# A change to a kernel

A Trainium2 kernel in Tile. Each change is traced through the code before it is run; then its result is given, and at the end why.

## The kernel

This version passes the check below. Parts that the changes do not touch are left out, as marked.

~~~python
from contextlib import ExitStack
import concourse.bass as bass
import concourse.tile as tile
from concourse import mybir
from concourse._compat import with_exitstack
F32 = mybir.dt.float32
I32 = mybir.dt.int32
U32 = mybir.dt.uint32
AF = mybir.ActivationFunctionType
ALU = mybir.AluOpType
AX = mybir.AxisListType
PSUM = bass.MemoryType.PSUM
B, D, C, NH, DH, KC = 4, 256, 1024, 16, 64, 4
HP = NH // 2
TC, TH = 32, 16
TP = 2 * TC
NE, NF = 8, 512
P = 128
CLIP = 5.0
SAFE = 4.99
SILU_MIN = -0.28
LN_EPS = 1e-5
NORM_EPS = 1e-12
GATE_MIN = 0.25
_C = {}
_at = 0
for _name, _w in (
    ("ident", P), ("iota8", NE), ("mask", HP * DH), ("sel", TH * P), ("zw", P + TH - 1), ("bones", 2),
):
    _C[_name] = (_at, _at + _w)
    _at += _w
C_COLS = _at
C_SHORT = P + NE
def by_batch(outside, rows):
    for h in range(2):
        for b in range(B):
            n, m = (h * B + b) * TH, (b * 2 + h) * TH
            yield outside[n : n + TH], rows[m : m + TH]
def modulation(tc, a, modt, run):
    nc = tc.nc
    CA, GA, CB, GB = 1, 2, 4, 5
    n = P // (B * run)
    with tc.tile_pool(name="m_sb", bufs=1) as mp, tc.tile_pool(
        name="m_ps", bufs=2, space=PSUM
    ) as mps:
        wmod = mp.tile([P, 2, 6 * D], F32, name="wmod")
        nc.scalar.dma_start(wmod, a["wmod"])
        cT = mp.tile([P, 2, B], F32, name="cT")
        nc.sync.dma_start(cT, a["cT"])
        scT = mp.tile([P, 2, B], F32, name="scT")
        nc.scalar.activation(scT, cT, AF.Silu)
        scB = mp.tile([P, 2, n, B, run], F32, name="scB")
        for dc in range(2):
            for x in range(n):
                nc.vector.tensor_copy(
                    scB[:, dc, x], scT[:, dc].unsqueeze(2).to_broadcast([P, B, run])
                )
        modf = modt.rearrange("p m d -> p (m d)")
        for g in range(3):
            ps = mps.tile([P, 512], F32, name="ps_mod")
            for dc in range(2):
                nc.tensor.matmul(
                    ps,
                    lhsT=scB[:, dc].rearrange("p h b t -> p (h b t)"),
                    rhs=wmod[:, dc, g * 512 : (g + 1) * 512],
                    start=(dc == 0),
                    stop=(dc == 1),
                )
            nc.scalar.copy(modf[:, g * 512 : (g + 1) * 512], ps)
        for m in (CA, CB):
            nc.vector.tensor_scalar_add(modt[:, m], modt[:, m], 1.0)
        for m in (GA, GB):
            sgn = mp.tile([P, D], F32, name=f"sgn{m}")
            nc.vector.tensor_scalar(sgn, modt[:, m], 0.0, 2.0, ALU.is_ge, ALU.mult)
            mag = mp.tile([P, D], F32, name=f"mag{m}")
            nc.vector.tensor_scalar(mag, modt[:, m], -1.0, None, ALU.mult)
            nc.vector.tensor_tensor(mag, mag, modt[:, m], ALU.max)
            nc.vector.tensor_scalar_max(mag, mag, GATE_MIN)
            nc.vector.scalar_tensor_tensor(
                modt[:, m], sgn, -1.0, mag, op0=ALU.add, op1=ALU.mult
            )
def layernorm(nc, modt, eps):
    def norm_mod(pool, x, shift, scale, name, eng=None):
        eng = eng or nc.vector
        st = pool.tile([P, 6], F32, name=f"{name}_st")
        nc.vector.bn_stats(st, x)
        mv = pool.tile([P, 2], F32, name=f"{name}_mv")
        nc.vector.bn_aggr(mv, st)
        rs = pool.tile([P, 1], F32, name=f"{name}_rs")
        nc.scalar.activation(rs, mv[:, 1:2], AF.Sqrt, bias=eps)
        nc.vector.reciprocal(rs, rs)
        h = pool.tile([P, D], F32, name=f"{name}_h")
        nc.vector.tensor_scalar(h, x, mv[:, 0:1], rs, ALU.subtract, ALU.mult)
        eng.tensor_tensor(h, h, modt[:, scale], ALU.mult)
        eng.tensor_tensor(h, h, modt[:, shift], ALU.add)
        return h
    return norm_mod
@with_exitstack
def adaln_block(ctx: ExitStack, tc: tile.TileContext, a: dict, out: bass.AP):
    nc = tc.nc
    nch = a["x"].shape[0]
    x1_dram = nc.dram_tensor("x1_scratch", [nch, P, D], F32, kind="Internal").ap()
    cst = ctx.enter_context(tc.tile_pool(name="cst", bufs=1))
    consts = cst.tile([P, C_SHORT], F32, name="consts")
    nc.sync.dma_start(consts, a["consts"][:, :C_SHORT])
    con = {k: consts[:, lo:hi] for k, (lo, hi) in _C.items() if hi <= C_SHORT}
    ones = cst.tile([P, P], F32, name="ones")
    nc.vector.memset(ones, 1.0)
    eps = cst.tile([P, 1], F32, name="eps")
    nc.vector.memset(eps, LN_EPS)
    modt = cst.tile([P, 6, D], F32, name="modt")
    modulation(tc, a, modt, TC)
    norm_mod = layernorm(nc, modt, eps)
    n_safe = cst.tile([1, 1], I32, name="n_safe")
    chunks(tc, a, nch, con, ones, norm_mod, modt, x1_dram, n_safe)
    experts(tc, a, nch, con, norm_mod, modt, x1_dram, out)
    safe = nc.values_load(n_safe, min_val=0, max_val=P)
    with tc.If(safe < P):
        steps(tc, a, nch, ones[0:1], eps, x1_dram)
        experts(tc, a, nch, con, norm_mod, modt, x1_dram, out)
@with_exitstack
def chunks(ctx, tc, a, nch, con, ones, norm_mod, modt, x1_dram, n_safe):
    nc = tc.nc
    SA, CA, GA = 0, 1, 2
    ident = con["ident"]
    npair = nch // 2
    wp = ctx.enter_context(tc.tile_pool(name="c_w", bufs=1))
    bp = ctx.enter_context(tc.tile_pool(name="c_buf", bufs=1))
    s1 = ctx.enter_context(tc.tile_pool(name="c_one", bufs=1))
    s2 = ctx.enter_context(tc.tile_pool(name="c_two", bufs=2))
    s3 = ctx.enter_context(tc.tile_pool(name="c_thr", bufs=3))
    ps_c = ctx.enter_context(tc.tile_pool(name="c_psc", bufs=3, space=PSUM))
    ps_s = ctx.enter_context(tc.tile_pool(name="c_pss", bufs=1, space=PSUM))
    ps_g = ctx.enter_context(tc.tile_pool(name="c_psg", bufs=3, space=PSUM))
    def weight(name, shape, eng):
        t = wp.tile(list(shape), F32, name=f"w_{name}")
        eng.dma_start(t, a[name])
        return t
    w_ab = weight("w_ab", (P, 2, 2 * NH), nc.sync).rearrange("x c (s h p) -> x c p s h", s=2, p=2)
    b_ab = weight("b_ab", (1, 2 * NH), nc.sync).rearrange("o (s h p) -> o p s h", s=2, p=2)
    conv = weight("conv", (P, 3, HP, KC + 1), nc.sync)
    w_o = weight("w_o", (P, HP // 2, 2, D), nc.scalar)
    b_gt = wp.tile([P, 2, HP // 2], F32, name="b_gt")
    for p in range(2):
        nc.sync.dma_start(b_gt[:, p], a["b_g"][0, p].rearrange("(h q) -> q h", q=P))
    bias = wp.tile([1, 2, 2, 2, HP, 2], F32, name="bias")
    for p in range(2):
        for par in range(2):
            nc.vector.tensor_copy(
                bias[:, p, :, par], b_ab[:, p].unsqueeze(3).to_broadcast([1, 2, HP, 2])
            )
    QC, KK, VC = 0, 1, 2
    S = bp.tile([P, 2, 2, HP, DH], F32, name="S")
    nc.gpsimd.memset(S, 0.0)
    eye = bp.tile([P, TC, TC], F32, name="eye")
    nc.gpsimd.memset(eye, 0.0)
    diag = lambda z: z.rearrange("p t s -> p (t s)")[:, 0 : TC * TC : TC + 1]
    nc.gpsimd.memset(diag(eye), 1.0)
    zero = bp.tile([P, TC], F32, name="zero")
    nc.gpsimd.memset(zero, 0.0)
    T_all = bp.tile([P, 2, TH * (TC + 1)], F32, name="T")
    nc.gpsimd.memset(T_all, 0.0)
    T = T_all.rearrange("p x y -> p (x y)")[:, : TC * TC].rearrange("p (s t) -> p s t", t=TC)
    T_blocks = T_all[:, :, : TH * TC].rearrange("p x (s t) -> p x s t", t=TC)
    T_diag = T_all.rearrange("p x y -> p (x y)")[:, : TC * TC : TC + 1]
    hT = [bp.tile([P, 2, B, KC - 1 + TP], F32, name=f"hT{i}") for i in range(2)]
    nc.gpsimd.memset(hT[0][:, :, :, : KC - 1], 0.0)
    worst = bp.tile([P, nch * 4], F32, name="worst")
    carry = [bp.tile([P, 2, HP // 2, 4], F32, name=f"carry{bh}") for bh in range(2)]
    for bh in range(2):
        nc.gpsimd.memset(carry[bh], 0.0)
    quads = [(b2, p, slice((2 * b2 + p) * 32, (2 * b2 + p) * 32 + 32)) for b2 in range(2) for p in range(2)]
    half_p = lambda p: slice(p * 64, p * 64 + 64)
    def after(ins, first):
        tc.add_manual_dep(
            ins.ins,
            first.ins.name,
            mybir.DependencyInfo(mybir.DependencyClass.NoSync, mybir.DependencyReason.DATA),
            reason="the first in a bank clears it",
        )
    x_of = {}
    def load_x(c):
        x_of[c] = s3.tile([P, D], F32, name="x", bufs=6)
        for there, here in by_batch(a["x"][c], x_of[c]):
            nc.sync.dma_start(here, there)
    def pre(g, r):
        h_t = hT[g % 2]
        if g > 0:
            nc.gpsimd.tensor_copy(h_t[:, :, :, : KC - 1], hT[1 - g % 2][:, :, :, TP:])
        r["x"] = []
        for par in range(2):
            x = x_of.pop(2 * g + par)
            h = norm_mod(s1, x, SA, CA, "ln1", nc.gpsimd)
            ps = ps_g.tile([P, 2, B, TC], F32, name="ps_h", tag="g")
            for dc in range(2):
                nc.tensor.transpose(
                    ps[:, dc].rearrange("p b t -> p (b t)"), h[:, dc * P : (dc + 1) * P], ident
                )
            t0 = KC - 1 + par * TC
            for dc in range(2):
                nc.scalar.copy(h_t[:, dc, :, t0 : t0 + TC], ps[:, dc])
            r["x"].append(x)
        for c in range(2 * g + 2, min(2 * g + 4, nch)):
            load_x(c)
        yield 3.0
        ps = ps_g.tile([P, 2, 2, HP, 2], F32, name="ps_ab", tag="g")
        for b2, p, q in quads:
            nc.tensor.matmul(
                ps[q].rearrange("p s x h b -> p (s x h b)"),
                lhsT=ones[0:1, 0:32],
                rhs=bias[:, p].rearrange("o s x h b -> o (s x h b)"),
                start=True,
                stop=False,
                skip_group_check=True,
            )
        for par in range(2):
# ... lines 217 to 227 left out
        ab_r = s1.tile([P, 2, 32], F32, name="ab_r")
        nc.scalar.activation(
            ab_r.rearrange("p s n -> p (s n)"), ps.rearrange("p s x h b -> p (s x h b)"), AF.Sigmoid
        )
        ab = s1.tile([P, 2, TC], F32, name="ab")
        nc.vector.transpose(ab.rearrange("p s t -> p (s t)"), ab_r.rearrange("p s n -> p (s n)"))
        al, be = ab[:, 0], ab[:, 1]
        arep = s1.tile([P, TC, TC], F32, name="arep")
        nc.gpsimd.tensor_copy(arep, al.unsqueeze(1).to_broadcast([P, TC, TC]))
        nc.gpsimd.memset(arep[:, :, 0], 0.0)
        gam = s1.tile([P, TC, TC], F32, name="gam")
# ... lines 239 to 241 left out
        kq = s2.tile([P, 2, HP, B, TP], F32, name="kq")
        v = s2.tile([P, HP, B, TP], F32, name="v")
        gate = s2.tile([P, 2, HP // 2, 2, 2, TP], F32, name="gate")
        r["v"], r["gate"] = v, gate
        def project(w, x, hp, o):
            ps = ps_g.tile([P, B, KC - 1 + TP], F32, name="ps_q", tag="g")
            for dc in range(2):
                nc.tensor.matmul(
                    ps, lhsT=w[:, dc], rhs=h_t[:, dc], start=(dc == 0), stop=(dc == 1)
                )
            taps = conv[:, x, hp]
            nc.scalar.activation(
                o, ps[:, :, 0:TP], AF.Identity, scale=taps[:, 0:1], bias=taps[:, KC : KC + 1]
            )
            for j in range(1, KC):
                nc.vector.scalar_tensor_tensor(
                    o, ps[:, :, j : j + TP], taps[:, j : j + 1], o, op0=ALU.mult, op1=ALU.add
                )
        def silu(z, hp):
            f = z[:, hp - 1 : hp + 1].rearrange("p h b t -> p (h b t)")
            nc.scalar.activation(f, f, AF.Silu)
        def others():
            for hp in range(HP):
                w = s3.tile([P, 2, 2, P], F32, name="w_qv", bufs=2)
                for x, i in ((QC, 0), (VC, 1)):
                    nc.sync.dma_start(w[:, :, i], a["w_qkv"][:, :, x, hp])
                wg = s3.tile([P, 2, P], F32, name="w_gt", bufs=2)
                h4, p = hp // 2, hp % 2
                nc.sync.dma_start(wg, a["w_g"][:, :, p, h4 * P : (h4 + 1) * P])
                project(w[:, :, 0], QC, hp, kq[:, 1, hp])
                yield
                project(w[:, :, 1], VC, hp, v[:, hp])
                ps = ps_g.tile([P, 2, 2, TP], F32, name="ps_gt", tag="g")
# ... lines 275 to 282 left out
                nc.scalar.activation(
                    gate[:, :, h4, :, p], ps, AF.Silu, bias=b_gt[:, p, h4 : h4 + 1]
                )
                if hp % 2:
                    silu(kq[:, 1], hp)
                    silu(v, hp)
                yield
        for hp in range(HP):
            w = s3.tile([P, 2, P], F32, name="w_k", bufs=2)
# ... lines 292 to 295 left out
            yield 1.4
        def gram(w):
            for bh in range(2):
                ps = ps_g.tile([P, 2, HP, TC], F32, name="ps_kk", tag="g")
                for par in range(2):
                    ts = slice(par * TC, par * TC + TC)
                    for hp in range(HP):
                        for b2, p, q in quads:
                            b = 2 * bh + b2
                            nc.tensor.matmul(
                                ps[q, par, hp],
                                lhsT=kq[half_p(p), 0, hp, b, ts],
                                rhs=kq[half_p(p), w, hp, b, ts],
                                start=True,
                                stop=True,
                            )
                yield bh, ps
        by_bh = lambda z: z.rearrange("p (x h b) t -> p b x h t", x=2, h=HP)
        kk_r = s1.tile([P, 32, TC], F32, name="kk_r")
        for bh, ps in gram(0):
            nc.scalar.copy(by_bh(kk_r)[:, bh], ps)
        kk = s1.tile([P, TC, TC], F32, name="kk")
        nc.vector.transpose(kk, kk_r.rearrange("p n t -> p t n"))
        nrm = s1.tile([P, TC], F32, name="nrm")
        nc.vector.tensor_scalar_max(nrm, diag(kk), NORM_EPS**2)
        nc.scalar.activation(nrm, nrm, AF.Sqrt)
        rk = s1.tile([P, TC], F32, name="rk")
        nc.vector.reciprocal(rk, nrm)
        w_t = s1.tile([P, TC], F32, name="w_t")
        nc.vector.tensor_tensor(w_t, be, rk, ALU.mult)
        wr = s1.tile([P, TC], F32, name="wr")
        nc.vector.tensor_tensor(wr, w_t, rk, ALU.mult)
        spread = s2.tile([P, 3, TC], F32, name="spread")
# ... lines 329 to 333 left out
        for b2, p, q in quads:
# ... lines 335 to 338 left out
        blocks = lambda z: [z[:, x * TH : (x + 1) * TH, x * TH : (x + 1) * TH] for x in range(2)]
        A = s1.tile([P, 2, TH, TH], F32, name="A")
# ... lines 341 to 349 left out
        dec = s2.tile([P, 32, TC], F32, name="dec")
        nc.vector.transpose(dec.rearrange("p n t -> p t n"), gam.rearrange("p s t -> p t s"))
        kd = s1.tile([P, 32, TC], F32, name="kd", tag="arep")
# ... lines 353 to 355 left out
        for t in range(1, TH):
            prod = s1.tile([P, 2, t, t], F32, name="prod", padded_shape=[P, 2, TH, TH])
# ... lines 358 to 367 left out
        kend = [s3.tile([P, 2, HP, DH], F32, name="kend") for _ in range(2)]
        kmax = s1.tile([P, 2, 2, HP], F32, name="kmax")
        def rows_of_k(par):
            ts = slice(par * TC, par * TC + TC)
            for bh in range(2):
                ps = ps_g.tile([P, HP, DH], F32, name="ps_kt", tag="g")
# ... lines 374 to 387 left out
        Tt = s2.tile([P, 32, TC], F32, name="Tt")
        nc.vector.transpose(Tt.rearrange("p n t -> p t n"), T.rearrange("p s t -> p t s"))
        Tn = s1.tile([P, 32, TH], F32, name="Tn", tag="A")
        nc.vector.transpose(Tn.rearrange("p n s -> p s n"), T[:, 0:TH])
        r_r = s1.tile([P, 32], F32, name="r_r")
        nc.vector.transpose(r_r, rk)
        Tr = s1.tile([P, 32, TH], F32, name="Tr")
# ... lines 395 to 399 left out
        ps = ps_g.tile([P, 32, TH], F32, name="ps_t1", tag="g")
# ... lines 401 to 403 left out
        low = s1.tile([P, 32, TH], F32, name="low", tag="prod")
# ... lines 405 to 408 left out
        ps = ps_g.tile([P, 32, TH], F32, name="ps_t2", tag="g")
# ... lines 410 to 414 left out
        for b2, p, q in quads:
# ... lines 416 to 419 left out
        ksum = s2.tile([P, 2, 2, 2, HP], F32, name="ksum")
# ... lines 421 to 424 left out
        def scaled(w):
            for par in range(2):
                ts = slice(par * TC, par * TC + TC)
                sc = s1.tile([P, HP, 2, 2, TC], F32, name="sc", tag=("kk", "arep")[par])
# ... lines 429 to 439 left out
                if w == 1:
                    last = s3.tile([P, HP, 2, 2], F32, name="last")
                    nc.gpsimd.tensor_copy(last, sc[:, :, :, :, TC - 1])
                    r["last"].append(last)
        for _ in rest:
            yield 1.4
        for bh, ps in gram(1):
# ... lines 447 to 450 left out
        r["kq"], r["Tt"], r["dec"], r["kend"], r["ksum"] = kq, Tt, dec, kend, ksum
    def chain(g, r):
        for par in range(2):
            yield from chunk(g, par, r)
            yield
    def chunk(g, par, r):
        ts = slice(par * TC, par * TC + TC)
        kq, v, Tt, dec = r["kq"], r["v"], r["Tt"], r["dec"]
        aR = s1.tile([P, 2, HP // 2, P], F32, name="aR")
        src = a_dram[g, par * 16 : par * 16 + 16].rearrange(
            "(h x b) q t -> x b h (q t)", h=HP // 2, x=2
        )
# ... lines 463 to 465 left out
        yT = s1.tile([P, HP // 2, 2, 2, 2, TC], F32, name="yT")
        for bh in range(2):
            n_of = lambda hp: par * 16 + hp * 2 + bh
            ps_z = ps_c.tile([P, HP, DH], F32, name="ps_z", tag="c")
# ... lines 470 to 494 left out
            z = s2.tile([P, HP, DH], F32, name="z")
            nc.scalar.copy(z, ps_z)
            ps_u = ps_c.tile([P, HP, DH], F32, name="ps_u", tag="c")
# ... lines 498 to 502 left out
            u = s2.tile([P, HP, DH], F32, name="u")
            nc.scalar.copy(u, ps_u)
            ps_o = ps_c.tile([P, HP, DH], F32, name="ps_o", tag="c")
# ... lines 506 to 529 left out
            for b2 in range(2):
                aS = s2.tile([P, HP, DH], F32, name="aS")
# ... lines 532 to 537 left out
                ps = ps_s.tile([P, HP, DH], F32, name=f"ps_s{b2}")
# ... lines 539 to 549 left out
            o = s2.tile([P, HP, DH], F32, name="o")
            nc.scalar.copy(o, ps_o)
            ps_y = ps_g.tile([P, HP // 2, 2, 2, TC], F32, name="ps_y", tag="g")
# ... lines 553 to 562 left out
            mag = s1.tile([P, HP, DH], F32, name="mag")
# ... lines 564 to 567 left out
            dif = s1.tile([P, HP, DH], F32, name="dif")
            up = s1.tile([P, HP, DH], F32, name="up")
# ... lines 570 to 573 left out
            a0 = s2.tile([P, HP // 2, 4], F32, name="a0")
# ... lines 575 to 577 left out
            for x, grow in enumerate((up, mag)):
                ps = ps_g.tile([P, HP // 2, P], F32, name="ps_b", tag="g")
# ... lines 580 to 583 left out
                c0 = s2.tile([P, HP // 2, 4], F32, name="c0")
# ... lines 585 to 587 left out
                bd = s1.tile([P, HP // 2, P], F32, name="bd")
                nc.vector.tensor_tensor_scan(
                    bd.rearrange("p h r -> p (h r)"),
                    aR[:, bh].rearrange("p h r -> p (h r)"),
                    ps.rearrange("p h r -> p (h r)"),
                    0.0,
                    ALU.mult,
                    ALU.add,
                )
                nc.gpsimd.tensor_copy(
                    carry[bh][:, x], bd.rearrange("p h (q t) -> p h q t", t=TC)[:, :, :, TC - 1]
                )
                at = ((2 * g + par) * 2 + bh) * 2 + x
                nc.vector.tensor_reduce(
                    worst[:, at : at + 1], bd.rearrange("p h r -> p (h r)"), AX.X, ALU.max
                )
            if bh == 0:
                yield
        ps_w = ps_g.tile([P, D], F32, name="ps_w", tag="g")
        for h4 in range(HP // 2):
            for p in range(2):
                nc.tensor.matmul(
                    ps_w,
                    lhsT=yT[:, h4, p].rearrange("p b c t -> p (b c t)"),
                    rhs=w_o[:, h4, p],
# ... lines 613 to 615 left out
        x1 = s1.tile([P, D], F32, name="x1")
        nc.vector.tensor_tensor(x1, ps_w, modt[:, GA], ALU.mult)
        nc.gpsimd.tensor_tensor(x1, x1, r["x"][par], ALU.add)
        nc.sync.dma_start(x1_dram[2 * g + par], x1)
    g_dram = nc.dram_tensor("g_scratch", [npair, 2, 2, 32, 2, TC], F32, kind="Internal").ap()
    a_dram = nc.dram_tensor("a_scratch", [npair, 32, 4, TC], F32, kind="Internal").ap()
    now = {}
    load_x(0)
    load_x(1)
    for _ in pre(0, now):
        pass
    PRE_US = 65.0
    for g in range(npair):
        new = {}
        parts = pre(g + 1, new) if g + 1 < npair else iter(())
        quarters = chain(g, now)
        spent = 0.0
        for x in range(4):
            while spent < (0.08 + 0.25 * x) * PRE_US:
                us = next(parts, None)
                if us is None:
                    break
                spent += us
            next(quarters)
        for _ in parts:
            pass
        now = new
    ok = s1.tile([P, 2], F32, name="ok")
    ext = s1.tile([P, 2], F32, name="ext")
    nc.vector.tensor_reduce(ext[:, 0:1], worst, AX.X, ALU.max)
    nul = s2.tile([P, 4 * HP * DH], F32, name="nul", tag="v")
    nc.vector.tensor_scalar(nul, S.rearrange("p b c h i -> p (b c h i)"), 0.0, None, ALU.mult)
    nc.vector.tensor_reduce(ext[:, 1:2], nul, AX.X, ALU.add)
    nc.vector.tensor_single_scalar(ok[:, 0:1], ext[:, 0:1], SAFE, ALU.is_le)
    nc.vector.tensor_single_scalar(ok[:, 1:2], ext[:, 1:2], 0.0, ALU.is_equal)
    nc.vector.tensor_tensor(ok[:, 0:1], ok[:, 0:1], ok[:, 1:2], ALU.mult)
    ps = ps_g.tile([1, 1], F32, name="ps_ok", tag="g")
    nc.tensor.matmul(ps, lhsT=ok[:, 0:1], rhs=ones[:, 0:1], start=True, stop=True)
    nc.vector.tensor_copy(n_safe, ps)
@with_exitstack
def steps(ctx, tc, a, nch, ones, eps, x1_dram):
    nc = tc.nc
    SA, CA, GA = 0, 1, 2
    wp = ctx.enter_context(tc.tile_pool(name="a_w", bufs=1))
    scon = wp.tile([P, C_COLS], F32, name="scon")
    nc.sync.dma_start(scon, a["consts"])
    con = {k: scon[:, lo:hi] for k, (lo, hi) in _C.items()}
    ident, mask, bones, zw = con["ident"], con["mask"], con["bones"], con["zw"]
    modt = wp.tile([P, 6, D], F32, name="modn")
    modulation(tc, a, modt, TH)
    norm_mod = layernorm(nc, modt, eps)
    sel = con["sel"].rearrange("p (t m) -> p t m", t=TH)
    bp = ctx.enter_context(tc.tile_pool(name="a_buf", bufs=1))
    sp = ctx.enter_context(tc.tile_pool(name="a_tmp", bufs=1))
    rp = ctx.enter_context(tc.tile_pool(name="a_ring", bufs=2))
    ps_d = ctx.enter_context(tc.tile_pool(name="a_psd", bufs=2, space=PSUM))
    ps_p = ctx.enter_context(tc.tile_pool(name="a_psp", bufs=2, space=PSUM))
    ps_y = ctx.enter_context(tc.tile_pool(name="a_psy", bufs=1, space=PSUM))
    ps_k = ctx.enter_context(tc.tile_pool(name="a_psk", bufs=1, space=PSUM))
    ps_m = ctx.enter_context(tc.tile_pool(name="a_psm", bufs=2, space=PSUM))
    def weight(name, shape, eng):
        t = wp.tile(list(shape), F32, name=f"w_{name}")
        eng.dma_start(t, a[name])
        return t
    x_sb = [bp.tile([P, D], F32, name=f"x_sb{i}") for i in range(1)]
# ... lines 681 to 690 left out
    S = [bp.tile([P, HP, DH], F32, name=f"S{b}") for b in range(B)]
    aS = [bp.tile([P, HP, DH], F32, name=f"aS{b}") for b in range(B)]
    ext = bp.tile([P, 3, HP, B, KC - 1 + TC], F32, name="ext")
    kq = [bp.tile([P, TH + half, P], F32, name=f"kq{half}") for half in range(2)]
    kz = [bp.tile([P, TH, P], F32, name=f"kz{half}") for half in range(2)]
    abc = [bp.tile([P, HP, B, TC], F32, name=f"abc{i}") for i in range(1)]
    v2 = [bp.tile([P, 2, HP, DH], F32, name=f"v2_{i}") for i in range(1)]
    hT = [bp.tile([P, 2, 2, B * TH], F32, name=f"hT{i}") for i in range(1)]
# ... lines 699 to 704 left out
    def pre(i):
        h = norm_mod(sp, x_sb[i], SA, CA, "ln1")
        ps_h = ps_m.tile([P, 2, 2, B, TH], F32, name="ps_h", tag="m")
        for dc in range(2):
# ... lines 709 to 711 left out
        hbt = sp.tile([P, 2, B, TC], F32, name="hbt")
        for dc in range(2):
# ... lines 714 to 716 left out
        ps_s = ps_m.tile([P, 2 * NH], F32, name="ps_s", tag="m")
        nc.tensor.matmul(ps_s, lhsT=ones, rhs=b_ab, start=True, stop=False)
        for dc in range(2):
            nc.tensor.matmul(ps_s, lhsT=hcol[dc], rhs=w_ab[:, dc], start=False, stop=(dc == 1))
        ab = sp.tile([P, 2, NH], F32, name="ab")
        nc.scalar.activation(ab.rearrange("p s h -> p (s h)"), ps_s, AF.Sigmoid)
        ps_v = ps_m.tile([P, 2, HP], F32, name="ps_bv", tag="m")
# ... lines 724 to 731 left out
        beta_r = sp.tile([P, 2, HP], F32, name="beta_r")
        nc.scalar.activation(beta_r, ps_v, AF.Sigmoid)
        nc.vector.tensor_copy(ext[:, :, :, :, : KC - 1], ext[:, :, :, :, TC:])
        act = sp.tile([P, 3, HP, B, TC], F32, name="act")
        for hp in range(HP):
            ps_q = ps_m.tile([P, 3, B, TC], F32, name="ps_q", tag="m")
# ... lines 738 to 763 left out
        vn = sp.tile([P, HP, 2, B, TH], F32, name="vn")
# ... lines 765 to 768 left out
        k2 = sp.tile([P, HP, B * TC], F32, name="k2", tag="k2")
# ... lines 770 to 772 left out
        ps_n = ps_m.tile([P, HP, 2], F32, name="ps_n", tag="m")
        for hp in range(HP):
            nc.tensor.matmul(ps_n[:, hp], lhsT=k2[:, hp], rhs=bones, start=True, stop=True)
        scl = sp.tile([P, 3, NH], F32, name="scl")
        nrm = sp.tile([P, NH], F32, name="nrm")
# ... lines 778 to 785 left out
        ps_t = ps_m.tile([NH, 3, P], F32, name="ps_t", tag="m")
        for s in range(3):
            nc.tensor.transpose(ps_t[:, s], scl[:, s], ident)
        sclT = sp.tile([NH, 3, P], F32, name="sclT")
        nc.scalar.copy(sclT, ps_t)
        ks = sp.tile([P, HP, B, TC], F32, name="ks", tag="k2")
        kn = sp.tile([P, HP, B, TC], F32, name="kn")
        for hp in range(HP):
            ps_b = ps_m.tile([P, 3, P], F32, name="ps_b", tag="m")
# ... lines 795 to 826 left out
        for half in range(2):
            ps_r = ps_m.tile([P, HP, DH], F32, name="ps_r", tag="m")
# ... lines 829 to 841 left out
    def gate_out(i, half, y):
        ps_g = ps_k.tile([P, HP * DH], F32, name="ps_g", tag="k")
# ... lines 844 to 854 left out
        g = sp.tile([P, HP * DH], F32, name="g")
        nc.scalar.activation(g, ps_g, AF.Silu)
        yg = sp.tile([P, HP * DH], F32, name="yg")
        nc.vector.tensor_tensor(yg, y, g, ALU.mult)
        ps_c = ps_k.tile([P, HP // 2, 2, 64], F32, name="ps_c", tag="k")
# ... lines 860 to 864 left out
    def post(i, x1_to, ygT):
        ps_o = ps_m.tile([P, D], F32, name="ps_o", tag="m")
        for h4 in range(HP // 2):
            for p in range(2):
                nc.tensor.matmul(
                    ps_o,
                    lhsT=ygT[:, h4, p].rearrange("p h n -> p (h n)"),
                    rhs=w_o[:, h4, p],
                    start=(h4 == 0 and p == 0),
                    stop=(h4 == HP // 2 - 1 and p == 1),
                )
        x1 = sp.tile([P, D], F32, name="x1")
        nc.vector.tensor_tensor(x1, ps_o, modt[:, GA], ALU.mult)
        nc.vector.tensor_tensor(x1, x1, x_sb[i], ALU.add)
        for there, here in by_batch(
            x1, x1_dram[bass.ds(x1_to, 1)].rearrange("c n d -> (c n) d")
        ):
            nc.sync.dma_start(here, there)
    def scan(i):
        ygT = sp.tile([P, HP // 2, 2, 2, 64], F32, name="ygT")
        y = None
        for s in range(TC + 1):
# ... lines 887 to 889 left out
            if s % 4 == 0 and not last:
                kdT = ps_k.tile([P, 4, P], F32, name="kdT", tag="k")
                for x in range(4):
                    nc.tensor.transpose(kdT[:, x], kz[half][:, t + x], ident)
                kd = rp.tile([P, 4, P], F32, name="kd", bufs=3)
                nc.scalar.copy(kd, kdT)
            pp = [ps_p.tile([P, HP * DH], F32, name="pp") for _ in range(2)]
            u = rp.tile([P, HP * DH], F32, name="u")
# ... lines 898 to 925 left out
            if not last:
                for b in range(B):
                    dd = ps_d.tile([P, HP, DH], F32, name="dd")
# ... lines 929 to 934 left out
                    )
                    nc.vector.tensor_tensor(aS[b], dd, aS[b], ALU.add)
                    nc.vector.tensor_scalar(S[b], aS[b], CLIP, -CLIP, ALU.min, ALU.max)
            if s > 0:
                ty = (s - 1) % TH
                if ty == 0:
                    y = ps_y.tile([P, HP * DH], F32, name="y")
# ... lines 942 to 948 left out
                if ty == TH - 1:
                    hy = (s - 1) // TH
                    ps_c = gate_out(i, hy, y)
                    nc.scalar.copy(ygT[:, :, :, hy], ps_c)
        return ygT
    with tc.For_i(0, nch, 1) as c:
        nc.sync.dma_start(x_sb[0], a["x"][bass.ds(c, 1)].rearrange("c n d -> (c n) d"))
        pre(0)
        post(0, c, scan(0))
@with_exitstack
def experts(ctx, tc, a, nch, con, norm_mod, modt, x1_dram, out):
    nc = tc.nc
    SB, CB, GB = 3, 4, 5
    ident, iota8 = con["ident"], con["iota8"]
    nsub = min(4, nch)
    wp = ctx.enter_context(tc.tile_pool(name="e_w", bufs=1))
    sp = ctx.enter_context(tc.tile_pool(name="e_sb", bufs=2))
    ps_h = ctx.enter_context(tc.tile_pool(name="e_psh", bufs=3, space=PSUM))
    ps_y = ctx.enter_context(tc.tile_pool(name="e_psy", bufs=3, space=PSUM))
    ps_m = ctx.enter_context(tc.tile_pool(name="e_psm", bufs=2, space=PSUM))
    rw = wp.tile([P, 2, NE], F32, name="rw")
    nc.sync.dma_start(rw, a["router"])
    b1 = wp.tile([P, NE, 4], F32, name="b1")
    nc.sync.dma_start(b1, a["b1"])
    b2 = wp.tile([NE, D], F32, name="b2")
    nc.sync.dma_start(b2, a["b2"])
    w1, w2 = [], []
    for e in range(NE):
        w1.append(wp.tile([P, 2, NF], F32, name=f"w1_{e}"))
        nc.scalar.dma_start(w1[e], a["w1"][e])
        w2.append(wp.tile([P, 4, D], F32, name=f"w2_{e}"))
        nc.scalar.dma_start(w2[e], a["w2"][e])
    for g in range(nch // nsub):
        x1 = sp.tile([P, nsub, D], F32, name="x1e", bufs=3)
        nc.sync.dma_start(x1, x1_dram[g * nsub : (g + 1) * nsub].rearrange("c p d -> p c d"))
        h2T = sp.tile([P, 2, nsub, P], F32, name="h2T")
        comb = sp.tile([P, nsub, NE], F32, name="comb")
        combT = sp.tile([NE, nsub, P], F32, name="combT")
        acc = sp.tile([P, nsub, D], F32, name="acc")
        for c in range(nsub):
            h = norm_mod(sp, x1[:, c], SB, CB, "ln2")
            ps_t = ps_m.tile([P, 2, P], F32, name="ps_t2", tag="m")
# ... lines 991 to 993 left out
            ps_l = ps_m.tile([P, NE], F32, name="ps_l", tag="m")
# ... lines 995 to 998 left out
            lg = sp.tile([P, NE], F32, name="lg")
            nc.vector.tensor_copy(lg, ps_l)
            top = sp.tile([P, NE], F32, name="top")
            idx = sp.tile([P, NE], U32, name="idx")
            nc.vector.max_with_indices(top, idx, lg)
            idf = sp.tile([P, 2], F32, name="idf")
            nc.vector.tensor_copy(idf, idx[:, 0:2])
            dif = sp.tile([P, 2], F32, name="dif")
            nc.vector.tensor_tensor(dif[:, 0:1], top[:, 0:1], top[:, 1:2], ALU.subtract)
            nc.vector.tensor_tensor(dif[:, 1:2], top[:, 1:2], top[:, 0:1], ALU.subtract)
            prob = sp.tile([P, 2], F32, name="prob")
            nc.scalar.activation(prob, dif, AF.Sigmoid)
            one = sp.tile([P, 2, NE], F32, name="one")
# ... lines 1012 to 1017 left out
            ps_ct = ps_m.tile([NE, P], F32, name="ps_ct", tag="m")
            nc.tensor.transpose(ps_ct, comb[:, c], ident)
            nc.vector.tensor_copy(combT[:, c], ps_ct)
            ps_b = ps_m.tile([P, D], F32, name="ps_b2", tag="m")
            nc.tensor.matmul(ps_b, lhsT=combT[:, c], rhs=b2, start=True, stop=True)
            nc.vector.tensor_copy(acc[:, c], ps_b)
        for e in range(NE):
            hm = sp.tile([P, 4, nsub, P], F32, name="hm")
            for fc in range(4):
                ps = ps_h.tile([P, nsub * P], F32, name="ps_hm")
# ... lines 1028 to 1038 left out
            for c in range(nsub):
                ps = ps_y.tile([P, D], F32, name="ps_ye")
# ... lines 1041 to 1050 left out
        for c in range(nsub):
            for there, here in by_batch(out[g * nsub + c], x1[:, c]):
                nc.sync.dma_start(there, here)
def _constants():
    import numpy as np
    f = np.float32
# ... lines 1057 to 1076 left out
    return packed, selh.reshape(NH, HP, P)
def _layout(i):
    import numpy as np
    def g(name):
        return np.asarray(i[name])
    def rows(w):
        return w.reshape(2, P, -1).transpose(1, 0, 2)
    x = g("L0_attn_hidden_states")
    nch = x.shape[1] // TC
# ... lines 1086 to 1119 left out
def kernel(**inputs):
# ... lines 1121 to 1124 left out
    aps = {
        k: nc.dram_tensor(f"in_{k}", v.shape, mybir.dt.from_np(v.dtype), kind="ExternalInput").ap()
        for k, v in arrays.items()
    }
    nch = arrays["x"].shape[0]
    out = nc.dram_tensor("out_0", (nch, P, D), F32, kind="ExternalOutput").ap()
# ... lines 1131 to 1136 left out
~~~

## The check

Each version is built for the chip and then run in the instruction-level simulator with its race detector on. The run must end, and the outputs must be finite and agree with the reference within bounds. A version can fail by a data race, a semaphore race, a deadlock, NaN or inf, wrong values, a read of memory that it has not written, or a refusal by the build. The simulator fills memory that was never written with NaN and refuses most reads of bytes that still belong to an earlier tile. Tile gives a tile its slot at its first write; tiles of one tag take their slots in the order in which the code first writes them, while other ready work may be reordered; a deadlock over slots is found when the kernel is built. The race detector takes semaphore waits and drains, with what follows from them, as order. Queue order serves between TensorE's matmuls and transposes, except in the row-tile case below; on another engine it does not order a compute instruction's write after an earlier compute instruction's read, whatever the distance. It also counts as data races, when nothing orders them, two engines on one PSUM bank and 32-partition quadrant, reads included; two matmuls from different row tiles of one tiling mode into one bank and quadrant; and two Pool instructions in which different Q7 cores both read or both write the same 16 partitions, the cores being counted from each operand's start partition. A wait on an engine's compute instruction covers its earlier compute instructions. Most reads of SBUF or PSUM bytes last written under another tensor's name are refused, padding included.

## Change 1, to the kernel above

~~~diff
--- before.py
+++ after.py
@@ -14,6 +14,7 @@
 HP = NH // 2
 TC, TH = 32, 16
 TP = 2 * TC
+BL = 256
 NE, NF = 8, 512
 P = 128
 CLIP = 5.0
@@ -94,6 +95,23 @@
         eng.tensor_tensor(h, h, modt[:, scale], ALU.mult)
         eng.tensor_tensor(h, h, modt[:, shift], ALU.add)
         return h
+    def stats(pool, xs, name):
+        mv = pool.tile([P, len(xs), 2], F32, name=f"{name}_mv")
+        for i, x in enumerate(xs):
+            st = pool.tile([P, 6], F32, name=f"{name}_st")
+            nc.vector.bn_stats(st, x)
+            nc.vector.bn_aggr(mv[:, i], st)
+        rs = pool.tile([P, len(xs)], F32, name=f"{name}_rs")
+        nc.scalar.activation(rs, mv[:, :, 1], AF.Sqrt, bias=eps)
+        nc.vector.reciprocal(rs, rs)
+        return [(mv[:, i, 0:1], rs[:, i : i + 1]) for i in range(len(xs))]
+    def apply(pool, x, stat, shift, scale, name, eng, **place):
+        h = pool.tile([P, D], F32, name=f"{name}_h", **place)
+        nc.vector.tensor_scalar(h, x, stat[0], stat[1], ALU.subtract, ALU.mult)
+        eng.tensor_tensor(h, h, modt[:, scale], ALU.mult)
+        eng.tensor_tensor(h, h, modt[:, shift], ALU.add)
+        return h
+    norm_mod.stats, norm_mod.apply = stats, apply
     return norm_mod
 @with_exitstack
 def adaln_block(ctx: ExitStack, tc: tile.TileContext, a: dict, out: bass.AP):
@@ -112,17 +130,36 @@
     modulation(tc, a, modt, TC)
     norm_mod = layernorm(nc, modt, eps)
     n_safe = cst.tile([1, 1], I32, name="n_safe")
-    chunks(tc, a, nch, con, ones, norm_mod, modt, x1_dram, n_safe)
-    experts(tc, a, nch, con, norm_mod, modt, x1_dram, out)
+    rt = Routes(nc, cst, nch, con, ones)
+    chunks(tc, a, nch, con, ones, norm_mod, modt, x1_dram, n_safe, rt)
+    blocks(tc, a, nch, con, modt, rt, out)
     safe = nc.values_load(n_safe, min_val=0, max_val=P)
     with tc.If(safe < P):
         steps(tc, a, nch, ones[0:1], eps, x1_dram)
         experts(tc, a, nch, con, norm_mod, modt, x1_dram, out)
+class Routes:
+    def __init__(self, nc, pool, nch, con, ones):
+        self.room = nch * P + BL
+        dram = lambda name, shape: nc.dram_tensor(name, shape, F32, kind="Internal").ap()
+        self.rows = dram("rows_scratch", [NE * self.room, D])
+        self.nb = 2 * nch * P // BL + NE - 1
+        self.outs = dram("outs_scratch", [self.nb * BL, D])
+        self.x1 = dram("x1_out_scratch", [nch, P, D])
+        self.of = pool.tile([P, nch, 2], F32, name="of_all")
+        self.row = pool.tile([P, nch, 2], F32, name="row_all")
+        self.dif = pool.tile([P, nch], F32, name="dif_all")
+        self.next = pool.tile([P, NE], F32, name="next")
+        nc.vector.tensor_scalar(self.next, con["iota8"], float(self.room), None, ALU.mult)
+        self.before = pool.tile([P, P], F32, name="before")
+        nc.vector.tensor_tensor_scan(self.before, ones, con["ident"], 0.0, ALU.mult, ALU.add)
+        nc.vector.tensor_tensor(self.before, self.before, con["ident"], ALU.subtract)
+        self.zero = pool.tile([P, D], F32, name="zero_row")
+        nc.gpsimd.memset(self.zero, 0.0)
 @with_exitstack
-def chunks(ctx, tc, a, nch, con, ones, norm_mod, modt, x1_dram, n_safe):
+def chunks(ctx, tc, a, nch, con, ones, norm_mod, modt, x1_dram, n_safe, rt):
     nc = tc.nc
-    SA, CA, GA = 0, 1, 2
-    ident = con["ident"]
+    SA, CA, GA, SB, CB = 0, 1, 2, 3, 4
+    ident, iota8 = con["ident"], con["iota8"]
     npair = nch // 2
     wp = ctx.enter_context(tc.tile_pool(name="c_w", bufs=1))
     bp = ctx.enter_context(tc.tile_pool(name="c_buf", bufs=1))
@@ -150,6 +187,7 @@
                 bias[:, p, :, par], b_ab[:, p].unsqueeze(3).to_broadcast([1, 2, HP, 2])
             )
     QC, KK, VC = 0, 1, 2
+    rw = weight("router", (P, 2, NE), nc.sync)
     S = bp.tile([P, 2, 2, HP, DH], F32, name="S")
     nc.gpsimd.memset(S, 0.0)
     eye = bp.tile([P, TC, TC], F32, name="eye")
@@ -178,19 +216,65 @@
             mybir.DependencyInfo(mybir.DependencyClass.NoSync, mybir.DependencyReason.DATA),
             reason="the first in a bank clears it",
         )
+    def route(c, x1, stat):
+        h = norm_mod.apply(s2, x1, stat, SB, CB, "ln2", nc.gpsimd)
+        ps = ps_g.tile([P, 2, P], F32, name="ps_h2", tag="g")
+        for dc in range(2):
+            nc.tensor.transpose(ps[:, dc], h[:, dc * P : (dc + 1) * P], ident)
+        hT2 = s1.tile([P, 2, P], F32, name="hT2", tag="prod", padded_shape=[P, 4, P])
+        nc.scalar.copy(hT2, ps)
+        yield
+        ps = ps_g.tile([P, NE], F32, name="ps_l", tag="g")
+        for dc in range(2):
+            nc.tensor.matmul(ps, lhsT=hT2[:, dc], rhs=rw[:, dc], start=(dc == 0), stop=(dc == 1))
+        lg = s1.tile([P, NE], F32, name="lg")
+        nc.vector.tensor_copy(lg, ps)
+        top = s1.tile([P, NE], F32, name="top")
+        idx = s1.tile([P, NE], U32, name="idx")
+        nc.vector.max_with_indices(top, idx, lg)
+        idf = rt.of[:, c]
+        nc.vector.tensor_copy(idf, idx[:, 0:2])
+        nc.vector.tensor_tensor(rt.dif[:, c : c + 1], top[:, 0:1], top[:, 1:2], ALU.subtract)
+        one = s1.tile([P, 2, NE], F32, name="one")
+        nc.vector.tensor_tensor(
+            one,
+            iota8.unsqueeze(1).to_broadcast([P, 2, NE]),
+            idf.unsqueeze(2).to_broadcast([P, 2, NE]),
+            ALU.is_equal,
+        )
+        both = s1.tile([P, NE], F32, name="both")
+        nc.vector.tensor_tensor(both, one[:, 0], one[:, 1], ALU.add)
+        yield
+        ps = ps_g.tile([P, 2, NE], F32, name="ps_rk", tag="g")
+        nc.tensor.matmul(ps[:, 0], lhsT=rt.before, rhs=both, start=True, stop=True)
+        nc.tensor.matmul(ps[:, 1], lhsT=ones, rhs=both, start=True, stop=True)
+        row = s1.tile([P, NE], F32, name="row")
+        nc.vector.tensor_tensor(row, ps[:, 0], rt.next, ALU.add)
+        nc.vector.tensor_tensor(rt.next, ps[:, 1], rt.next, ALU.add)
+        nc.vector.tensor_tensor(one, one, row.unsqueeze(1).to_broadcast([P, 2, NE]), ALU.mult)
+        nc.vector.tensor_reduce(rt.row[:, c], one, AX.X, ALU.add)
+        at = s2.tile([P, 2], U32, name="at")
+        nc.vector.tensor_copy(at, rt.row[:, c])
+        for k in range(2):
+            nc.gpsimd.indirect_dma_start(
+                out=rt.rows,
+                out_offset=bass.IndirectOffsetOnAxis(ap=at[:, k : k + 1], axis=0),
+                in_=h,
+                in_offset=None,
+            )
     x_of = {}
     def load_x(c):
-        x_of[c] = s3.tile([P, D], F32, name="x", bufs=6)
+        x_of[c] = s3.tile([P, D], F32, name="x", bufs=8)
         for there, here in by_batch(a["x"][c], x_of[c]):
             nc.sync.dma_start(here, there)
     def pre(g, r):
         h_t = hT[g % 2]
         if g > 0:
             nc.gpsimd.tensor_copy(h_t[:, :, :, : KC - 1], hT[1 - g % 2][:, :, :, TP:])
-        r["x"] = []
+        r["x"] = [x_of.pop(2 * g + par) for par in range(2)]
+        stat = norm_mod.stats(s1, r["x"] + [x for _, x in r["done"]], "ln")
         for par in range(2):
-            x = x_of.pop(2 * g + par)
-            h = norm_mod(s1, x, SA, CA, "ln1", nc.gpsimd)
+            h = norm_mod.apply(s1, r["x"][par], stat[par], SA, CA, "ln1", nc.gpsimd, tag="Tr", padded_shape=[P, 2 * D])
             ps = ps_g.tile([P, 2, B, TC], F32, name="ps_h", tag="g")
             for dc in range(2):
                 nc.tensor.transpose(
@@ -199,10 +283,11 @@
             t0 = KC - 1 + par * TC
             for dc in range(2):
                 nc.scalar.copy(h_t[:, dc, :, t0 : t0 + TC], ps[:, dc])
-            r["x"].append(x)
         for c in range(2 * g + 2, min(2 * g + 4, nch)):
             load_x(c)
-        yield 3.0
+        routes = [route(*r["done"][i], stat[2 + i]) for i in range(len(r["done"]))]
+        route_on = lambda: [next(z, None) for z in routes]
+        yield 4.0
         ps = ps_g.tile([P, 2, 2, HP, 2], F32, name="ps_ab", tag="g")
         for b2, p, q in quads:
             nc.tensor.matmul(
@@ -293,7 +378,9 @@
             project(w, KK, hp, kq[:, 0, hp])
             if hp % 2:
                 silu(kq[:, 0], hp)
-            yield 1.4
+            if hp in (0, 2, 4):
+                route_on()
+            yield 2.2
         def gram(w):
             for bh in range(2):
                 ps = ps_g.tile([P, 2, HP, TC], F32, name="ps_kk", tag="g")
@@ -613,20 +700,32 @@
                     start=(h4 == 0 and p == 0),
                     stop=(h4 == HP // 2 - 1 and p == 1),
                 )
-        x1 = s1.tile([P, D], F32, name="x1")
-        nc.vector.tensor_tensor(x1, ps_w, modt[:, GA], ALU.mult)
-        nc.gpsimd.tensor_tensor(x1, x1, r["x"][par], ALU.add)
+        x1 = r["x"][par]
+        add = s1.tile([P, D], F32, name="add", tag="bd", padded_shape=[P, 2 * D])
+        nc.vector.tensor_tensor(add, ps_w, modt[:, GA], ALU.mult)
+        nc.gpsimd.tensor_tensor(x1, x1, add, ALU.add)
         nc.sync.dma_start(x1_dram[2 * g + par], x1)
+        nc.sync.dma_start(
+            rt.x1[2 * g + par].rearrange("(h b t) d -> b h (t d)", h=2, b=B),
+            x1_dram[2 * g + par].rearrange("(b h t) d -> b h (t d)", h=2, b=B),
+        )
+        r["out"].append((2 * g + par, x1))
     g_dram = nc.dram_tensor("g_scratch", [npair, 2, 2, 32, 2, TC], F32, kind="Internal").ap()
     a_dram = nc.dram_tensor("a_scratch", [npair, 32, 4, TC], F32, kind="Internal").ap()
-    now = {}
+    rows = rt.rows.rearrange("(e n p) d -> n p e d", e=NE, p=P)
+    blank = iter(range(nch + BL // P))
+    def clear(count):
+        for _, n in zip(range(count), blank):
+            nc.scalar.dma_start(rows[n], rt.zero.unsqueeze(1).to_broadcast([P, NE, D]))
+    now = {"done": [], "out": []}
     load_x(0)
     load_x(1)
     for _ in pre(0, now):
-        pass
-    PRE_US = 65.0
+        clear(2)
+    PRE_US = 74.0
+    before = []
     for g in range(npair):
-        new = {}
+        new = {"done": before, "out": []}
         parts = pre(g + 1, new) if g + 1 < npair else iter(())
         quarters = chain(g, now)
         spent = 0.0
@@ -636,10 +735,20 @@
                 if us is None:
                     break
                 spent += us
+                if g == 0:
+                    clear(2)
             next(quarters)
         for _ in parts:
             pass
-        now = new
+        clear(nch)
+        before = now["out"]
+        if g + 1 < npair:
+            now = new
+        if g + 2 >= npair:
+            stat = norm_mod.stats(s1, [x for _, x in before], "ln")
+            routes = [route(*before[i], stat[i]) for i in range(2)]
+            while [z for z in routes if next(z, routes) is None]:
+                pass
     ok = s1.tile([P, 2], F32, name="ok")
     ext = s1.tile([P, 2], F32, name="ext")
     nc.vector.tensor_reduce(ext[:, 0:1], worst, AX.X, ALU.max)
@@ -955,6 +1064,162 @@
         nc.sync.dma_start(x_sb[0], a["x"][bass.ds(c, 1)].rearrange("c n d -> (c n) d"))
         pre(0)
         post(0, c, scan(0))
+@with_exitstack
+def blocks(ctx, tc, a, nch, con, modt, rt, out):
+    nc = tc.nc
+    GB = 5
+    ident, iota8 = con["ident"], con["iota8"]
+    NS = BL // P
+    NB = rt.nb
+    NJ = nch * P // BL
+    OVER = 1.0 / BL
+    kp = ctx.enter_context(tc.tile_pool(name="b_keep", bufs=1))
+    wp = ctx.enter_context(tc.tile_pool(name="b_w", bufs=3))
+    sp = ctx.enter_context(tc.tile_pool(name="b_sb", bufs=2))
+    cp = ctx.enter_context(tc.tile_pool(name="b_co", bufs=4))
+    ps_t = ctx.enter_context(tc.tile_pool(name="b_pst", bufs=2, space=PSUM))
+    ps_h = ctx.enter_context(tc.tile_pool(name="b_psh", bufs=4, space=PSUM))
+    ps_y = ctx.enter_context(tc.tile_pool(name="b_psy", bufs=2, space=PSUM))
+    def small(name, *shape):
+        return kp.tile([P, *shape], F32, name=name)
+    iota = small("iota", NB)
+    nc.vector.memset(iota, 1.0)
+    step = small("step", NB)
+    nc.vector.memset(step, 1.0)
+    nc.vector.tensor_tensor_scan(iota, step, iota, -1.0, ALU.mult, ALU.add)
+    base = small("base", NE)
+    nc.vector.tensor_scalar(base, iota8, float(rt.room), None, ALU.mult)
+    cnt = small("cnt", NE)
+    nc.vector.tensor_tensor(cnt, rt.next, base, ALU.subtract)
+    nc.vector.tensor_scalar(cnt, cnt, OVER, None, ALU.mult)
+    over = small("over", NE, NJ)
+    nc.vector.tensor_tensor(
+        over,
+        cnt.unsqueeze(2).to_broadcast([P, NE, NJ]),
+        iota[:, :NJ].unsqueeze(1).to_broadcast([P, NE, NJ]),
+        ALU.is_gt,
+    )
+    nb = small("nb", NE)
+    nc.vector.tensor_reduce(nb, over, AX.X, ALU.add)
+    end = small("end", NE)
+    nc.vector.tensor_tensor_scan(end, step[:, :NE], nb, 0.0, ALU.mult, ALU.add)
+    of = small("of", NB)
+    past = small("past", NB, NE - 1)
+    nc.vector.tensor_tensor(
+        past,
+        iota.unsqueeze(2).to_broadcast([P, NB, NE - 1]),
+        end[:, : NE - 1].unsqueeze(1).to_broadcast([P, NB, NE - 1]),
+        ALU.is_ge,
+    )
+    nc.vector.tensor_reduce(of, past, AX.X, ALU.add)
+    off = small("off", NE)
+    nc.vector.tensor_tensor(off, nb, end, ALU.subtract)
+    nc.vector.scalar_tensor_tensor(off, off, float(BL), base, op0=ALU.mult, op1=ALU.add)
+    pick = small("pick", NB, NE)
+    nc.vector.tensor_tensor(
+        pick,
+        of.unsqueeze(2).to_broadcast([P, NB, NE]),
+        iota8.unsqueeze(1).to_broadcast([P, NB, NE]),
+        ALU.is_equal,
+    )
+    nc.vector.tensor_tensor(pick, pick, off.unsqueeze(1).to_broadcast([P, NB, NE]), ALU.mult)
+    row = small("row", NB)
+    nc.vector.tensor_reduce(row, pick, AX.X, ALU.add)
+    nc.vector.scalar_tensor_tensor(row, iota, float(BL), row, op0=ALU.mult, op1=ALU.add)
+    last = small("last", 1)
+    nc.vector.tensor_scalar(last, nb[:, NE - 1 :], -1.0, 0.0, ALU.add, ALU.max)
+    nc.vector.tensor_scalar(last, last, float(BL), float((NE - 1) * rt.room), ALU.mult, ALU.add)
+    nc.vector.tensor_tensor(row, row, last.to_broadcast([P, NB]), ALU.min)
+    table = kp.tile([1, NB, 2], I32, name="table")
+    nc.vector.tensor_copy(table[:, :, 0], of[0:1])
+    nc.vector.tensor_copy(table[:, :, 1], row[0:1])
+    mine = kp.tile([P, 2 * nch, NE], F32, name="mine")
+    nc.vector.tensor_tensor(
+        mine,
+        rt.of.rearrange("p c k -> p (c k)").unsqueeze(2).to_broadcast([P, 2 * nch, NE]),
+        iota8.unsqueeze(1).to_broadcast([P, 2 * nch, NE]),
+        ALU.is_equal,
+    )
+    nc.vector.tensor_tensor(
+        mine, mine, off.unsqueeze(1).to_broadcast([P, 2 * nch, NE]), ALU.mult
+    )
+    atf = kp.tile([P, 2 * nch], F32, name="atf")
+    nc.vector.tensor_reduce(atf, mine, AX.X, ALU.add)
+    nc.vector.tensor_tensor(atf, rt.row.rearrange("p c k -> p (c k)"), atf, ALU.subtract)
+    at_b = kp.tile([P, nch, 2], U32, name="at_b")
+    nc.vector.tensor_copy(at_b.rearrange("p c k -> p (c k)"), atf)
+    at = kp.tile([P, nch, 2], U32, name="at_out")
+    dif = kp.tile([P, nch], F32, name="dif_out")
+    gate = kp.tile([P, D], F32, name="gate_out")
+    for to, src in ((at, at_b), (dif, rt.dif), (gate, modt[:, GB])):
+        for there, here in by_batch(to, src):
+            nc.scalar.dma_start(there, here)
+    SP = [mybir.EngineType.SP]
+    for i in range(NB):
+        e = nc.values_load(table[:, i, 0:1], engines=SP, min_val=0, max_val=NE - 1)
+        r0 = nc.values_load(table[:, i, 1:2], engines=SP, min_val=0, max_val=NE * rt.room - BL)
+        hb = wp.tile([P, NS, D], F32, name="hb")
+        nc.sync.dma_start(hb, rt.rows[bass.ds(r0, BL)].rearrange("(s p) d -> p s d", p=P))
+        w1 = wp.tile([P, 2, NF], F32, name="w1")
+        nc.sync.dma_start(w1, a["w1"][bass.ds(e, 1)].rearrange("o p c f -> (o p) c f"))
+        w2 = wp.tile([P, 4, D], F32, name="w2")
+        nc.sync.dma_start(w2, a["w2"][bass.ds(e, 1)].rearrange("o p c f -> (o p) c f"))
+        b1 = wp.tile([P, 4], F32, name="b1")
+        nc.sync.dma_start(b1, a["b1"][:, bass.ds(e, 1)].rearrange("p o c -> p (o c)"))
+        b2 = wp.tile([P, D], F32, name="b2")
+        nc.sync.dma_start(
+            b2, a["b2"][bass.ds(e, 1)].rearrange("o d -> (o d)").partition_broadcast(P)
+        )
+        ps = ps_t.tile([P, 2, NS, P], F32, name="ps_t")
+        for s in range(NS):
+            for dc in range(2):
+                nc.tensor.transpose(ps[:, dc, s], hb[:, s, dc * P : (dc + 1) * P], ident)
+        hT = sp.tile([P, 2, BL], F32, name="hT")
+        nc.vector.tensor_copy(hT.rearrange("p c n -> p (c n)"), ps.rearrange("p c s n -> p (c s n)"))
+        hm = sp.tile([P, 4, BL], F32, name="hm")
+        for fc in range(4):
+            ps = ps_h.tile([P, BL], F32, name="ps_hm")
+            for dc in range(2):
+                nc.tensor.matmul(
+                    ps,
+                    lhsT=w1[:, dc, fc * P : (fc + 1) * P],
+                    rhs=hT[:, dc],
+                    start=(dc == 0),
+                    stop=(dc == 1),
+                )
+            nc.scalar.activation(hm[:, fc], ps, AF.Gelu, bias=b1[:, fc : fc + 1])
+        yb = sp.tile([P, NS, D], F32, name="yb", bufs=3)
+        for s in range(NS):
+            ps = ps_y.tile([P, D], F32, name="ps_yb")
+            for fc in range(4):
+                nc.tensor.matmul(
+                    ps, lhsT=hm[:, fc, s * P : (s + 1) * P], rhs=w2[:, fc],
+                    start=(fc == 0), stop=(fc == 3),
+                )
+            nc.vector.tensor_tensor(yb[:, s], ps, b2, ALU.add)
+        nc.gpsimd.dma_start(rt.outs[i * BL : (i + 1) * BL].rearrange("(s p) d -> p s d", p=P), yb)
+    prob = kp.tile([P, 2, nch], F32, name="prob")
+    for k, sign in enumerate((1.0, -1.0)):
+        nc.scalar.activation(prob[:, k], dif, AF.Sigmoid, scale=sign)
+    for c in range(nch):
+        x1 = cp.tile([P, D], F32, name="x1o")
+        nc.sync.dma_start(x1, rt.x1[c])
+        y = []
+        for k in range(2):
+            y.append(cp.tile([P, D], F32, name=f"y{k}"))
+            nc.gpsimd.indirect_dma_start(
+                out=y[k],
+                out_offset=None,
+                in_=rt.outs,
+                in_offset=bass.IndirectOffsetOnAxis(ap=at[:, c, k : k + 1], axis=0),
+            )
+        nc.scalar.mul(y[0], y[0], prob[:, 0, c : c + 1])
+        nc.vector.scalar_tensor_tensor(
+            y[0], y[1], prob[:, 1, c : c + 1], y[0], op0=ALU.mult, op1=ALU.add
+        )
+        nc.vector.tensor_tensor(y[0], y[0], gate, ALU.mult)
+        nc.vector.tensor_tensor(x1, x1, y[0], ALU.add)
+        nc.scalar.dma_start(out[c], x1)
 @with_exitstack
 def experts(ctx, tc, a, nch, con, norm_mod, modt, x1_dram, out):
     nc = tc.nc
~~~

### Trace

1. Hunks in order.
 - `BL = 256`.
 - `layernorm` gains `stats` and `apply`.
 - `adaln_block` builds `Routes` in pool `cst` and runs `blocks` in place of the first `experts`.
 - `Routes` makes DRAM `rows`, `outs`, `x1` and tiles `of`, `row`, `dif`, `next`, `before`, `zero`.
 - `chunks` adds `rw`, the generator `route` (tags g, prod), `x` with 8 slots, `ln1_h` under tag Tr, and `route_on` at hp 0, 2, 4.
 - The chunk tail updates x in place, with `add` under tag bd, and copies it to `rt.x1`.
 - The driver adds `clear`, `before` and tail routing.
 - `blocks` does expert work by dynamic row and expert index.

2. Space in `chunks`, in bytes per partition, since it looks close.
 - cst: 544+512+32+6144+32 = 7264, plus Routes 32+512+1024 = 1568, plus 20·nch.
 - c_w: 256+128+480+8192+32+512+64 = 9664.
 - c_buf: 8192+4096+128+4224+4288+256 = 21184, plus 16·nch.
 - c_one: arep, gam, kk_r, kk, aR, yT are 24576; A, prod, Tr, mag, dif, up, bd are 14336; the small ones about 1664. That is 40576.
 - c_two: kq 32768, v 16384, gate 16384, dec and Tt 16384, z/u/aS/o 16384, spread 768, ksum 512, a0/c0 256, ln2_h 2048, at 64. That is 101952.
 - c_thr: x 8192, weights 8192, kend 12288, last 384. That is 29056.
 - The sum is 211264 + 36·nch. With nch = 16 it is 211840, against about 208 KiB. The tiles visible fit, by about 1 KiB. The padded shapes (`[P, 4, P]` is 2048 B, `[P, 2 * D]` is 2048 B) equal the tags they join.
 - Lines 681 to 690 are left out, so the total of `steps`, which sees the 1.5 KiB growth in cst, cannot be formed.

3. PSUM. `chunks` keeps 3+2+3 banks; the new ps_h2, ps_l, ps_rk use tag g and each fits one bank. `blocks` has 2+4+2 = 8; its ps_t is 2·2·128 fp32 = 2 KiB. Fits.

4. Do two routes in lockstep over single slots deadlock? `route_on` runs stage 1 of A, then of B. hT2 (tag prod, one slot) of B is first written while A's hT2 is still to be read in stage 2. B's `nc.scalar.copy(hT2, ps)` waits for A's ps_l matmuls. Those need only rw, hT2(A) and a g slot. B's ps_h2 holds one g slot; the K projections between use the other two and release them by their own reads. A's ps_l therefore gets a slot, and the copy on ScalarE can be passed by other ready work. No cycle.

5. The same question for `one` and `both`. B's `one` waits for A's stage 3, which reads both(A), one(A), `rt.next` and a g slot. B waits on DVE holding no g slot, since `tensor_copy(lg, ps)` came before. `row` has its first writes in A, B order. A's stage 3 takes no data from B's stage 2: `rt.of[:, c]` are distinct columns; in tag g its ps_rk only comes after B's ps_l, which needs nothing of A's stage 3. In the tail the g order is h2A, h2B, lA, lB, rkA, rkB: lA takes the third slot, which frees h2B's copy. This resolves too.

6. Driver by hand. At g=0 pre(1) has done=[]; then before = out of pair 0. At g=1 pre(2) routes pair 0. At g=npair-2 pre(npair-1) routes pair npair-3, then the tail routes npair-2; at the last g the tail routes npair-1. Every chunk is routed once. `while [z ... next(z, routes) is None]` makes trips 1 and 2 yield None and trip 3 finish stage 3, returning the default. Three stages all run.

7. x slots. In pre(g+2), pairs g (done), g+1, g+2 and the newly loaded g+3 are live: 8 tiles, `bufs=8`. Pair g+4 replaces pair g in pre(g+3), after pair g's `apply`. The in-place `x1 += add` follows pre's statistics and normalisation reads of that x; Tile orders the write after them.

8. Are all rows written before they are read? room = nch·128+256, so n runs nch+2. `blank` has nch+2 items. pre(0) clears two per yield, and it yields at least 9 times; `clear(nch)` follows at g=0, giving at least 18+nch. `zip` draws from the range first, so it loses no blank. The first scatter is traced at g=1, or in a tail after `clear(nch)`. Clear and scatter name the same DRAM tensor, so Tile sees the write-after-write.

9. Ranks. The scan gives before[p,t]=1 for t≥p; minus ident it is strict, so the matmul counts p<m. ps[:, 1] sums all rows into `rt.next`. The two `start=True` matmuls use disjoint columns; the PSUM page of the Trainium skill says the flag clears bits and not data, and neither group accumulates further. Row indices are below 2^24, exact. The strict rank gives each token its own row of an expert, so each scatter has unique indices.

10. Tables. iota starts from -1 with ones: 0, 1, .... nb = number of j < NJ with cnt/256 > j, the ceiling; the largest cnt nch·128 gives NJ. Total blocks ≤ 2·nch·128/256+7 = NB. off = base-256·start; row = base+256·(i-start). For surplus i, of=7 and `min` clamps to the last block, or to 7·room when nb[7]=0, which is cleared memory. Output index = rt.row-off = rank+256·start, a row that some block writes. The maximum r0 lies inside `NE * rt.room - BL`. The in-place scan of `iota` has element-for-element aliasing only.

11. Order of tokens. `by_batch(to, src)` moves src row (b,h) to (h,b); `rt.x1` is written as (h b t) from (b h t). `gate`, `at`, `dif`, x1 and `out[c]` agree. The probabilities sigmoid(±dif) match the former two differences.

12. Operand rules. The change's GpSimd compute ops read SBUF only: h, modt, x1, add. Indirect DMA is on GpSimd, as the DMA page requires. Matmul outputs are read by DVE or ACT, with one PSUM input each. U32 offsets come from DVE casts. `nc.scalar.mul` with a [P,1] operand is a scale pointer, which the activation page permits. All of `outs` is written by the NB block stores before the gathers, through one tensor name. Dynamic weights are read only from inputs with `bass.ds(e, 1)` shapes that match.

13. Weighing: no printed line leads to a failure. The riskiest new access is the one-slot hT2/one/both pair in lockstep, closed by A's stage 2 and 3 needing nothing that B holds for ever. Residual risk lies in the near-full SBUF of `chunks`, the unseen total of `steps`, and SP registers for the many loaded values. The forecast is a pass.

Verdict before the run: it passes the check (chance of passing: 75 in 100).

### Result

The version passed the check. It also gave the right result on a Trainium2 chip.

## Why change 1 passed

A near version was refused by the build:

~~~text
ValueError: Not enough space for pool "c_thr" with 30.375 kb per partition, max_allocated=0 in MemoryType.SB. There was 27.03125 kb per partition left
  Pool allocated at kernel.py:166
  line 1381, in kernel: adaln_block(tc, aps, out)
~~~

From that version to this one (the hunks that bear on the fault; 7 others are left out):

~~~diff
--- before.py
+++ after.py
@@ -106,6 +106,6 @@
         nc.vector.reciprocal(rs, rs)
         return [(mv[:, i, 0:1], rs[:, i : i + 1]) for i in range(len(xs))]
-    def apply(pool, x, stat, shift, scale, name, eng):
-        h = pool.tile([P, D], F32, name=f"{name}_h")
+    def apply(pool, x, stat, shift, scale, name, eng, **place):
+        h = pool.tile([P, D], F32, name=f"{name}_h", **place)
         nc.vector.tensor_scalar(h, x, stat[0], stat[1], ALU.subtract, ALU.mult)
         eng.tensor_tensor(h, h, modt[:, scale], ALU.mult)
@@ -143,7 +143,9 @@
         dram = lambda name, shape: nc.dram_tensor(name, shape, F32, kind="Internal").ap()
         self.rows = dram("rows_scratch", [NE * self.room, D])
-        self.outs = dram("outs_scratch", [NE * self.room, D])
+        self.nb = 2 * nch * P // BL + NE - 1
+        self.outs = dram("outs_scratch", [self.nb * BL, D])
         self.x1 = dram("x1_out_scratch", [nch, P, D])
-        self.at = pool.tile([P, nch, 2], U32, name="at")
+        self.of = pool.tile([P, nch, 2], F32, name="of_all")
+        self.row = pool.tile([P, nch, 2], F32, name="row_all")
         self.dif = pool.tile([P, nch], F32, name="dif_all")
         self.next = pool.tile([P, NE], F32, name="next")
@@ -220,5 +222,5 @@
         for dc in range(2):
             nc.tensor.transpose(ps[:, dc], h[:, dc * P : (dc + 1) * P], ident)
-        hT2 = s1.tile([P, 2, P], F32, name="hT2")
+        hT2 = s1.tile([P, 2, P], F32, name="hT2", tag="prod", padded_shape=[P, 4, P])
         nc.scalar.copy(hT2, ps)
         yield
@@ -231,5 +233,5 @@
         idx = s1.tile([P, NE], U32, name="idx")
         nc.vector.max_with_indices(top, idx, lg)
-        idf = s1.tile([P, 2], F32, name="idf")
+        idf = rt.of[:, c]
         nc.vector.tensor_copy(idf, idx[:, 0:2])
         nc.vector.tensor_tensor(rt.dif[:, c : c + 1], top[:, 0:1], top[:, 1:2], ALU.subtract)
@@ -251,11 +253,11 @@
         nc.vector.tensor_tensor(rt.next, ps[:, 1], rt.next, ALU.add)
         nc.vector.tensor_tensor(one, one, row.unsqueeze(1).to_broadcast([P, 2, NE]), ALU.mult)
-        rows = s1.tile([P, 2], F32, name="rows")
-        nc.vector.tensor_reduce(rows, one, AX.X, ALU.add)
-        nc.vector.tensor_copy(rt.at[:, c], rows)
+        nc.vector.tensor_reduce(rt.row[:, c], one, AX.X, ALU.add)
+        at = s2.tile([P, 2], U32, name="at")
+        nc.vector.tensor_copy(at, rt.row[:, c])
         for k in range(2):
             nc.gpsimd.indirect_dma_start(
                 out=rt.rows,
-                out_offset=bass.IndirectOffsetOnAxis(ap=rt.at[:, c, k : k + 1], axis=0),
+                out_offset=bass.IndirectOffsetOnAxis(ap=at[:, k : k + 1], axis=0),
                 in_=h,
                 in_offset=None,
@@ -263,5 +265,5 @@
     x_of = {}
     def load_x(c):
-        x_of[c] = s3.tile([P, D], F32, name="x", bufs=6)
+        x_of[c] = s3.tile([P, D], F32, name="x", bufs=8)
         for there, here in by_batch(a["x"][c], x_of[c]):
             nc.sync.dma_start(here, there)
@@ -273,5 +275,5 @@
         stat = norm_mod.stats(s1, r["x"] + [x for _, x in r["done"]], "ln")
         for par in range(2):
-            h = norm_mod.apply(s1, r["x"][par], stat[par], SA, CA, "ln1", nc.gpsimd)
+            h = norm_mod.apply(s1, r["x"][par], stat[par], SA, CA, "ln1", nc.gpsimd, tag="Tr", padded_shape=[P, 2 * D])
             ps = ps_g.tile([P, 2, B, TC], F32, name="ps_h", tag="g")
             for dc in range(2):
@@ -699,7 +701,8 @@
                     stop=(h4 == HP // 2 - 1 and p == 1),
                 )
-        x1 = s3.tile([P, D], F32, name="x1", bufs=4)
-        nc.vector.tensor_tensor(x1, ps_w, modt[:, GA], ALU.mult)
-        nc.gpsimd.tensor_tensor(x1, x1, r["x"][par], ALU.add)
+        x1 = r["x"][par]
+        add = s1.tile([P, D], F32, name="add", tag="bd", padded_shape=[P, 2 * D])
+        nc.vector.tensor_tensor(add, ps_w, modt[:, GA], ALU.mult)
+        nc.gpsimd.tensor_tensor(x1, x1, add, ALU.add)
         nc.sync.dma_start(x1_dram[2 * g + par], x1)
         nc.sync.dma_start(
~~~

SBUF space in `chunks` was the easiest thing to break.

**Near version.** Its printed `c_thr` tiles are `x` 6 × 1024, `x1` 4 × 1024, the weights 8192, `kend` 12288 and `last` 384. That is 31104 bytes, the message's 30.375 kb, against 27.03125 kb (27680 bytes) left.

**This version.**
- It drops the separate `x1` ring: `x1 = r["x"][par]` adds in place, and `bufs=8` keeps those tiles until routing. `c_thr` falls to 29056 bytes.
- That alone still exceeds 27680. `tag="Tr"` for `ln1_h` and `tag="prod"` for `hT2` return 1024 bytes each to `c_one`, and `add` shares `bd` at no cost.
- Dropping `idf` and `rows` saves 64 bytes, which the new `at` ring spends. The net growth of `of` and `row` over the old `at` is 8·nch.
- The room left is therefore 29728 − 8·nch, a spare of 672 − 8·nch: 544 bytes if nch is 16.

The deciding rule, that a pool must fit what is left, comes from the message. The sizes come from the code.

Sharing makes slots wait. The two lockstep routes resolve because A's later stages need nothing that B keeps. Eight `x` slots cover the four live pairs: done, waiting, current and loading. The build and the chip run agree.

The trace in hindsight. The forecast was right. Step 2 decided it, with steps 4, 5 and 7 closing the waits caused by the sharing. The sum in step 2 covers printed tiles only and took nch = 16, which is not printed. Its "by about 1 KiB" overstates the margin: the near message implies 672 − 8·nch, or 544 bytes at that nch. Its "1.5 KiB growth in cst" leaves out its own 20·nch: the growth is 1568 + 20·nch, or 1888 bytes at nch = 16. The other recounted numbers hold: the slot order, the clears, the ranks and the block table. The result settles the doubts about the total in `steps`, the room in `chunks` and the SP registers.

To carry over. When a change lengthens a tile's life in a nearly full SBUF, add up every pool in bytes, treat a total from partly printed code as a lower bound, and for each tag joined to save room check that the earlier tile's readers can finish without the later one.
